# A change to a kernel

A Trainium2 kernel in raw Bass. Each change is traced through the code before it is run; then its result is given, and at the end why.

## The inputs

The reference program's inputs, by name, type and shape:

~~~text
L0_attn_hidden_states: float32 [16, 256, 128]
L0_attn_Wq: float32 [128, 128]
L0_attn_bq: float32 [128]
L0_attn_Wk: float32 [128, 128]
L0_attn_bk: float32 [128]
L0_attn_Wv: float32 [128, 128]
L0_attn_bv: float32 [128]
L0_attn_W1: float32 [128, 128]
L0_attn_b1: float32 [128]
L0_attn_W2: float32 [128, 16]
L0_attn_b2: float32 [16]
L0_ffn_router_w: float32 [32, 128]
L0_ffn_router_bias: float32 [32]
L0_ffn_gate_w: float32 [32, 128, 128]
L0_ffn_up_w: float32 [32, 128, 128]
L0_ffn_down_w: float32 [32, 128, 128]
L0_ffn_sgate_w: float32 [512, 128]
L0_ffn_sup_w: float32 [512, 128]
L0_ffn_sdown_w: float32 [128, 512]
L1_attn_ln1_g: float32 [128]
L1_attn_ln1_b: float32 [128]
L1_attn_ln2_g: float32 [128]
L1_attn_ln2_b: float32 [128]
L1_attn_time_decay: float32 [128]
L1_attn_time_first: float32 [128]
L1_attn_time_mix_k: float32 [128]
L1_attn_time_mix_v: float32 [128]
L1_attn_time_mix_r: float32 [128]
L1_attn_att_Wk: float32 [128, 128]
L1_attn_att_Wv: float32 [128, 128]
L1_attn_att_Wr: float32 [128, 128]
L1_attn_att_Wo: float32 [128, 128]
L1_attn_cm_k: float32 [128]
L1_attn_cm_r: float32 [128]
L1_attn_ffn_Wk: float32 [512, 128]
L1_attn_ffn_Wr: float32 [128, 128]
L1_attn_ffn_Wv: float32 [128, 512]
L1_ffn_shared_w1: float32 [512, 128]
L1_ffn_shared_w2: float32 [128, 512]
L1_ffn_experts_w1: float32 [8, 512, 128]
L1_ffn_experts_w2: float32 [8, 128, 512]
L1_ffn_gate_w: float32 [8, 128]
~~~

## The kernel

This version passes the check below. Parts that the changes do not touch are left out, as marked.

~~~python
import itertools
from contextlib import ExitStack
import numpy as np
import concourse.bass as bass
from concourse import mybir
F32 = mybir.dt.float32
F32R = mybir.dt.float32r
BF16 = mybir.dt.bfloat16
I32 = mybir.dt.int32
ALU = mybir.AluOpType
ACT = mybir.ActivationFunctionType
AX = mybir.AxisListType
P = 128
NB, T = 16, 256
TILES = NB * T // P
GROUPS = 8
TPG = TILES // GROUPS
GW = TPG * P
BPG = GW // T
TPB = T // P
N = TILES * P
HEADS, HD = 16, 8
# ... lines 23 to 26 left out
HQ = 4
E0, K0, SH0 = 32, 4, 4
E1, K1, CH1 = 8, 2, 4
# ... lines 30 to 35 stand in the diff
STD_EPS = 1e-6
ROOT_SEED = 1597463007.0
ROOT_STEPS = 3
FROM = 1
# ... lines 40 to 42 left out
def at(tile, start, size=P):
    return tile[:, bass.ds(start, size)]
# ... lines 45 to 72 left out
class Chain:
    def __init__(self, eng, sem, base=0):
        self.eng, self.sem, self.base, self.n = eng, sem, base, 0
    def mark(self, ins):
        self.n += 1
        ins.then_inc(self.sem, 1)
    def wait(self):
        self.eng.wait_ge(self.sem, FROM + self.base + self.n)
    def link(self, ins):
        self.mark(ins)
        self.wait()
def build(nc, a, out):
    top = ExitStack()
    with top:
        def keep(name, cols, dt=F32, rows=P):
            return top.enter_context(nc.sbuf_tensor(name, [rows, cols], dt))
        ready, taken, spent = [], [], []
        def ready_semaphores(n):
            engines = (nc.sync, nc.scalar, nc.vector, nc.gpsimd, nc.tensor)
            for i in range(n):
                ready.append(nc.alloc_semaphore(f"ready_{next(serial)}"))
                engines[i % len(engines)].sem_inc(ready[-1], FROM)
# ... lines 95 to 98 left out
        def plain_semaphore(name):
            return nc.alloc_semaphore(f"{name}_{next(serial)}")
# ... lines 101 to 104 left out
        def renew_semaphores(pool):
            for x in spent:
                pool.sem_clear(x)
            for x in spent:
                pool.sem_inc(x, FROM)
        serial = itertools.count()
        ready_semaphores(124)
        x_tok = keep("x_tok", N)
        y_tok = keep("y_tok", N)
        h_tok = keep("h_tok", N)
        ident = keep("ident", P)
        ones = keep("ones", P)
        stats = keep("stats", TILES * 6)
        mean = keep("mean", TILES)
        rstd = keep("rstd", TILES)
        spread = keep("spread", TILES)
        root_tmp = keep("root_tmp", 2 * TILES)
        g_stats, g_mv = keep("g_stats", TPG * 6), keep("g_mv", TPG * 2)
        g_rstd, g_var = (keep(n, TPG) for n in ("g_rstd", "g_var"))
        scale_y1, shift_y1, shift_x1 = (keep(n, TILES) for n in ("scale_y1", "shift_y1", "shift_x1"))
# ... lines 125 to 132 stand in the diff
            c.mark(nc.vector.tensor_tensor(mean_, s[:, :, 1], s[:, :, 4], ALU.add))
            c.link(nc.vector.tensor_tensor(tmp_, s[:, :, 1], s[:, :, 4], ALU.subtract))
            c.mark(nc.vector.tensor_scalar(mean_, mean_, 0.5, None, ALU.mult))
# ... lines 136 to 173 left out
        def merged_root(c, st, mean_, rstd_, tmp_):
# ... lines 175 to 187 left out
        def group_stats(c, src, st):
# ... lines 189 to 195 left out
        def transposes(pe, src, banks, ready, done, evacuated, which):
            for g in which:
# ... lines 198 to 203 left out
                last.then_inc(done, 1)
        with ExitStack() as s:
            x_loaded = [semaphore("x_loaded") for _ in range(XPARTS)]
            made = semaphore("constants_made")
            with nc.Block() as block:
                @block.sync
                def _(sp):
                    per = NB // XPARTS
                    for i in range(XPARTS):
                        sp.dma_start(x_tok[:, i * per * T:(i + 1) * per * T].rearrange("p (b u c) -> p b u c", u=TPB, c=P),
# ... lines 214 to 219 left out
                @block.gpsimd
                def _(pool):
                    nc.gpsimd.memset(ident[:, :], 0.0).then_inc(made, 1)
# ... lines 223 to 228 stand in the diff
            c_in = {n: c_weights.enter_context(nc.sbuf_tensor("c_" + n, [P, a[n].shape[1]], F32)) for n in RWKV_IN}
            routed(nc, a, locals(), 0)
            phase_over()
# ... lines 232 to 234 left out
def attention0(nc, a, env):
    x_tok, y_tok, h_tok = env["x_tok"], env["y_tok"], env["h_tok"]
    ident, ones = env["ident"], env["ones"]
    phase = ExitStack()
    with phase:
# ... lines 240 to 250 left out
        pick_made, rows_cleared = env["plain_semaphore"]("pick_made"), env["plain_semaphore"]("rows_cleared")
        with ExitStack() as s:
            def tb(name, cols, dt=F32, rows=P):
                return s.enter_context(nc.sbuf_tensor(name, [rows, cols], dt))
# ... lines 255 to 262 left out
            h_fm = tb("h_fm", N)
# ... lines 264 to 269 left out
            weights, cleared = sem("weights"), sem("w2_cleared")
# ... lines 271 to 274 left out
            qk_ps, qk_sb, turned_ps, turned_sb = map(sem, ("qk_ps", "qk_sb", "turned_ps", "turned_sb"))
            up_ps = {x: sem(f"up_{x}_ps") for x in "qk"}
# ... lines 277 to 281 left out
            NQ, GPH, HT = LO // 2, GROUPS // 2, TILES // 2
# ... lines 283 to 285 left out
            with nc.Block() as block:
                @block.sync
                def _(sp):
                    for n in w:
                        sp.dma_start(w[n][:, :], a[n]).then_inc(weights, 16)
                    for n in b:
                        sp.dma_start(b[n][:, :], a[n]).then_inc(weights, 16)
                    for i, n in enumerate("qk"):
                        sp.dma_start(w_qk[:, i * P:(i + 1) * P], a["W" + n]).then_inc(weights, 16)
                        sp.dma_start(b_qk[:, i * P:(i + 1) * P],
                                     a["b" + n].rearrange("c o -> o c").partition_broadcast(P)).then_inc(weights, 16)
                    sp.wait_ge(cleared, FROM + 4)
                    for r in range(2):
                        sp.dma_start(w2[:, r * HR:r * HR + HEADS], a["W2"]).then_inc(weights, 16)
# ... lines 300 to 308 stand in the diff
                    nc.gpsimd.memset(b2[:, :], 0.0).then_inc(cleared, 1)
                    pool.wait_ge(cleared, FROM + 2)
                    nc.gpsimd.memset(part_weight[0:P // 2, :], 1.0).then_inc(cleared, 1)
                    nc.gpsimd.memset(part_weight[P // 2:P, :], 0.5).then_inc(cleared, 1)
                @block.tensor
                def _(pe):
                    env["transposes"](pe, h_tok, ps[6:8], rows_ready, fm_ps, fm_sb, range(GPH))
                    pe.wait_ge(weights, FROM + WLOADS * 16)
                    hf = h_fm[:, :].rearrange("p (b t l) -> p l b t", t=HI, l=LO)
# ... lines 318 to 343 left out
                    def step(g, u):
                        if not is_at(g, GROUPS):
# ... lines 346 to 348 left out
                            for x in "qk":
                                pe.wait_ge(up_sb[x], FROM + g)
                                nc.tensor.matmul(up[x][:, :], w["W1"][:, :], at(rows_fm[x], g * GW, GW),
                                                 start=True, stop=True).then_inc(up_ps[x], 1)
# ... lines 353 to 367 left out
                def _(act):
# ... lines 369 to 389 left out
                    for g in range(GROUPS):
# ... lines 391 to 393 left out
                        nc.scalar.activation(v_fm[:, :], ps[2][:, :], ACT.Identity,
                                             bias=b["bv"][:, :]).then_inc(v_sb, 1)
                        for x in "qk":
                            act.wait_ge(up_ps[x], FROM + g + 1)
                            act.wait_ge(pr_ps[x], FROM + g)
                            nc.scalar.activation(gelu[x][:, :], up[x][:, :], ACT.Gelu,
                                                 bias=b["b1"][:, :]).then_inc(up_sb[x], 1)
# ... lines 401 to 403 left out
                def _(dve):
                    c = Chain(dve, self_done)
                    mean, rstd, spread = env["mean"], env["rstd"], env["spread"]
# ... lines 407 to 459 left out
                    steps = 2 + 2 * BPG
# ... lines 461 to 495 left out
        with ExitStack() as s:
            def tb(name, cols, dt=F32, rows=P):
                return s.enter_context(nc.sbuf_tensor(name, [rows, cols], dt))
# ... lines 499 to 529 left out
            HT = TILES // 2
# ... lines 531 to 539 left out
            with nc.Block() as block:
# ... lines 541 to 652 left out
                def _(act):
# ... lines 654 to 699 left out
                    for t in range(ACT_TILES):
                        nc.scalar.activation(h_tok[:, t * P:(t + 1) * P], x_tok[:, t * P:(t + 1) * P], ACT.Identity,
                                             bias=shift_x[:, t:t + 1], scale=rstd[:, t:t + 1]).then_inc(front_normed, 1)
# ... lines 703 to 783 left out
                def _(pe):
# ... lines 785 to 806 left out
                    def spread_q(b_, quad):
                        on_dve = quad < QS // 2
                        done, read = (q_ps_dve, masks_dve) if on_dve else (q_ps_act, masks_act)
# ... lines 810 to 860 left out
def routed(nc, a, env, layer):
    x_tok, y_tok, h_tok, ident = (env[n] for n in ("x_tok", "y_tok", "h_tok", "ident"))
    stats, mean, rstd, spread = (env[n] for n in ("stats", "mean", "rstd", "spread"))
    gated = layer == 0
    E, K, SH, WE = ((E0, K0, SH0, WE0), (E1, K1, CH1, WE1))[layer]
    pre = f"e{layer}_"
    LW = E + 8
    NP, PT, GPP = 2, TILES // 2, GROUPS // 2
    PE_COLS = PT * E
    JT = -(-(K * PT + E - 1) // TPG) * TPG
    JQ = JT // TPG
# ... lines 872 to 889 stand in the diff
    with ExitStack() as s:
        def tb(name, cols, dt=F32, rows=P):
            return s.enter_context(nc.sbuf_tensor(pre + name, [rows, cols], dt))
        def bank(name, n=1):
            return s.enter_context(nc.psum_tensor(pre + "ps_" + name, [P, n * GW], F32))
        SPLIT = (("sgate0", SH * P), ("sup0", SH * P)) if gated else (("sw1", SH * P),)
        w_hi = {n: tb(n + "_hi", c, F32R) for n, c in SPLIT}
        w_lo = {n: tb(n + "_lo", c, F32R) for n, c in SPLIT}
        w_down = tb("w_down", SH * P)
        w_all = tb("w_all", E * WE)
        router, bias = tb("router", E), tb("bias", E) if gated else None
        scale_y, shift_y, shift_x = env["scale_y1"], env["shift_y1"], env["shift_x1"]
        ADDED, SCALED, NORMED = GPP, 2, GPP if gated else 2
# ... lines 903 to 907 left out
        count, padded, ends, base = (tb(n, E) for n in ("count", "padded", "ends", "base"))
        upto = tb("upto", PE_COLS)
        tile_start, below, owner = tb("tile_start", 1), tb("below", E), tb("owner", 1)
        gates, places = tb("gates", TILES * E), tb("places", TILES * E)
        place8 = tb("place8", TILES * 8)
        rows_of = env["rows_of0"] if gated else tb("rows_of", TILES * K, I32)
        tile_cols = tb("tile_cols", NP * JT, I32, rows=1)
# ... lines 915 to 937 stand in the diff
        B = best[:, :].rearrange("p (t e) -> p t e", e=8)
        C = chosen[:, :].rearrange("p (t e) -> p t e", e=8)
# ... lines 940 to 951 left out
        small, big, staged = map(sem, ("small", "big", "staged"))
        hi_made, lo_made, constants = map(sem, ("hi_made", "lo_made", "constants"))
        y_scaled, y_normed, x_added, x_scaled = map(sem, ("y_scaled", "y_normed", "x_added", "x_scaled"))
        stats_own, root_own, hi_sb, table_read = map(sem, ("stats_own", "root_own", "hi_sb", "table_read"))
        h_ready, fm_ps, fm_sb, lo_sb, logit_ps, logit_sb = map(
            sem, ("h_ready", "fm_ps", "fm_sb", "lo_sb", "logit_ps", "logit_sb"))
        shifted, exped, mask_ready, counted, summed, ranked, placed, owner_ready, owner_ps = map(
            sem, ("shifted", "exped", "mask_ready", "counted", "summed", "ranked", "placed", "owner_ready", "owner_ps"))
        dve_own, gate_ps, up_ps, silu_ready, hidden_ready, sum_ps, sum_out = map(
            sem, ("dve_own", "gate_ps", "up_ps", "silu_ready", "hidden_ready", "sum_ps", "sum_out"))
        scattered = [plain(f"scattered{i}") for i in range(3)]
        loaded = [sem(f"loaded{i}") for i in range(XB)]
        stored = [sem(f"stored{i}") for i in range(YB)]
        gathered = [plain(f"gathered{i}") for i in range(GB)]
        x_ps, x_sb, first_ps, t_silu, t_hidden, h_ps, h_sb, y_ps, y_sb = map(
            sem, ("x_ps", "x_sb", "first_ps", "t_silu", "t_hidden", "h_ps", "h_sb", "y_ps", "y_sb"))
        combined, own = sem("combined"), sem("own")
        c_loaded = sem("c_loaded") if gated else None
        normed, x_ready = sem("normed"), sem("x_ready")
# ... lines 971 to 973 left out
        def bank_x(n):
            return ring[(3 * (n - TURN_X) + 1) % 4] if gated else ps_x[0]
# ... lines 976 to 979 left out
        def tile(x, t):
            return x[:, t * P:(t + 1) * P]
        def group(x, g):
            return x[:, g * GW:(g + 1) * GW]
        with nc.Block() as block:
            @block.sync
            def _(sp):
                sp.dma_start(router[:, :], a["router" if gated else "gate_w1"]).then_inc(small, 16)
# ... lines 988 to 994 stand in the diff
                    sp.dma_start(w_all[:, i * WC:(i + 1) * WC],
                                 a["w0" if gated else "w1"][:, i * WC:(i + 1) * WC]).then_inc(big, 16)
                if gated:
                    for n in RWKV_IN:
                        sp.dma_start(env["c_in"][n][:, :], a[n]).then_inc(c_loaded, 16)
                sp.wait_ge(lo_made, FROM + len(SPLIT))
                def load(n):
                    part, q = divmod(n, JQ)
                    if q == 0:
                        last = (part + 1) * PT * K // 2 - 1
                        for pair in range(last - 2, last + 1):
# ... lines 1006 to 1025 stand in the diff
                                     group(x_tok, g).rearrange("p (b u c) -> p b u c", u=TPB, c=P)).then_inc(
                                         x_stats_done, 16)
                    sp.wait_ge(x_stats_done, FROM + 16 * GROUPS)
                else:
                    for i in range(YB):
                        sp.wait_ge(stored[i], FROM + 16 * ((QUADS - 1 - i) // YB + 1))
                    sp.wait_ge(c_loaded, FROM + 16 * len(RWKV_IN))
            @block.gpsimd
            def _(pool):
# ... lines 1035 to 1037 left out
                flow3 = flow[:, :].rearrange("p (e t) -> p e t", t=PT)
                nc.gpsimd.memset(flow3[:, :, 0:1], 0.0).then_inc(constants, 1)
                nc.gpsimd.memset(flow3[:, :, 1:PT], 1.0).then_inc(constants, 1)
                nc.gpsimd.iota(tile_start[:, 0:1], pattern=[[P * P, 1]], base=0, channel_multiplier=P,
                               allow_small_or_imprecise_dtypes=True).then_inc(constants, 1)
                pool.wait_ge(constants, FROM + 6)
                nc.gpsimd.affine_select(out=later[:, :], in_=later[:, :], compare_op=ALU.is_ge, fill=0.0, base=0,
# ... lines 1045 to 1081 stand in the diff
                    if g >= NORMED:
                        pe.wait_ge(h_ready, FROM + g + 1 - NORMED)
                    pe.wait_ge(fm_sb, FROM + g)
                    for t in range(TPG):
                        last = nc.tensor.transpose(ps_t[:, t * P:(t + 1) * P], tile(h_tok, g * TPG + t), ident[:, :])
                    last.then_inc(fm_ps, 1)
                def route(g):
# ... lines 1089 to 1098 left out
                    last.then_inc(logit_ps, 1)
# ... lines 1100 to 1108 left out
                def owners(part):
                    pe.wait_ge(owner_ready, FROM + part + 1)
                    nc.tensor.matmul(ps_l[0:1, 0:P], owner[:, :], ident[:, :], start=True, stop=True).then_inc(owner_ps, 1)
# ... lines 1112 to 1116 left out
                def shared_first(n):
# ... lines 1118 to 1120 left out
                    if i == 0:
                        pe.wait_ge(lo_sb, FROM + g + 1)
                    pe.wait_ge(hidden_ready, FROM + max(n - 1, 0))
                    if gated:
                        products(ps_gu[n % 2][:, 0:GW], "sgate0", i * P, g).then_inc(gate_ps, 1)
                        products(ps_gu[n % 2][:, GW:2 * GW], "sup0", i * P, g).then_inc(up_ps, 1)
                    else:
                        products(ps_up[n % 2][:, :], "sw1", i * P, g).then_inc(up_ps, 1)
# ... lines 1129 to 1169 left out
                cols = [[pe.alloc_register(f"{pre}col{i}_{t}") for t in range(TPG)] for i in range(4)]
                top = (E - 1) * WE
                def turn_x(q):
                    pe.wait_ge(loaded[q % XB], FROM + 16 * (q // XB + 1))
                    if gated:
                        pe.wait_ge(y_sb if q == JQ else h_sb, FROM + (q if q == JQ else max(q - TURN_X - TURN_H, 0)))
                    else:
# ... lines 1177 to 1183 stand in the diff
                    pe.wait_ge(x_sb, FROM + n + 1)
                    pe.wait_ge(t_hidden, FROM + max(n - 1, 0))
                    for t in range(TPG):
# ... lines 1187 to 1191 left out
                def turn_h(n):
                    pe.wait_ge(t_hidden, FROM + n + 1)
                    pe.wait_ge(y_sb, FROM + max(n + TURN_H - 1 - DOWN, 0))
# ... lines 1195 to 1198 left out
                def down(n):
                    pe.wait_ge(h_sb, FROM + n + 1)
                    pe.wait_ge(x_sb, FROM + min(n + DOWN + TURN_X, (n // JQ + 1) * JQ))
# ... lines 1202 to 1230 left out
                def down_wide(n):
                    q, t = divmod(n, TPG)
                    pe.wait_ge(h_sb, FROM + n + 1)
                    if t == 0:
                        pe.wait_ge(y_sb, FROM + max(q - 1, 0))
# ... lines 1236 to 1265 left out
            def combine_slot(n):
# ... lines 1267 to 1272 left out
            def _(act):
                def norm_y(g):
                    act.wait_ge(y_scaled, FROM + 1)
                    for t in range(g * TPG, (g + 1) * TPG):
                        last = nc.scalar.activation(tile(y_tok, t), tile(y_tok, t), ACT.Identity,
                                                    bias=shift_y[:, t:t + 1], scale=scale_y[:, t:t + 1])
                    last.then_inc(y_normed, 1)
                def norm_x(g):
                    if g // 2 >= SCALED:
                        act.wait_ge(x_scaled, FROM + g // 2 + 1 - SCALED)
                    for t in range(g * TPG, (g + 1) * TPG):
                        last = nc.scalar.activation(tile(h_tok, t), tile(x_tok, t), ACT.Identity,
                                                    bias=shift_x[:, t:t + 1], scale=rstd[:, t:t + 1])
# ... lines 1286 to 1294 stand in the diff
                    dst = G[:, part * PT:(part + 1) * PT]
                    nc.scalar.activation(dst, dst, ACT.Exp).then_inc(exped, 1)
                def shared(n):
# ... lines 1298 to 1301 left out
                    else:
                        act.wait_ge(up_ps, FROM + n + 1)
# ... lines 1304 to 1373 left out
                def y_out(q):
                    act.wait_ge(y_ps, FROM + q + 1)
                    if q >= YB:
                        act.wait_ge(stored[q % YB], FROM + 16 * (q // YB))
                    nc.scalar.activation(y_rows[q % YB][:, :], bank_y(q)[:, :], ACT.Copy).then_inc(y_sb, 1)
                for first, end in RUNS if gated else ():
                    for q in range(first, first + TURN_X):
                        x_out(q)
                    for n in range(first, end + DOWN):
# ... lines 1383 to 1388 left out
                        if n - DOWN >= first:
# ... lines 1390 to 1392 left out
                for n in range(0 if gated else QUADS * TPG + TURN_H):
                    if n < QUADS * TPG:
                        silu_out(n)
                    if n >= TURN_H:
# ... lines 1397 to 1402 stand in the diff
                cs, cr = Chain(dve, stats_own), Chain(dve, root_own)
                def add_x(g):
                    dve.wait_ge(y_normed, FROM + g + 1 - ADDED)
                    nc.vector.tensor_tensor(group(x_tok, g), group(x_tok, g), group(y_tok, g), ALU.add).then_inc(x_added, 1)
                    yield
                    dve.wait_ge(x_added, FROM + g + 1 - ADDED)
                    for t in range(g * TPG, (g + 1) * TPG):
                        cs.mark(nc.vector.bn_stats(stats[:, t * 6:t * 6 + 6], tile(x_tok, t)))
                        yield
                def x_scales(pair):
                    t0, t1 = 2 * pair * TPG, 2 * (pair + 1) * TPG
                    own_var, own_tmp = rstd[:, t0:t1], spread[:, t0:t1]
                    cs.wait()
                    yield from env["merge_steps"](cr, stats[:, t0 * 6:t1 * 6], mean[:, t0:t1], own_var, own_tmp, P // 2)
# ... lines 1417 to 1419 left out
                    yield from env["inverse_root_steps"](cr, rstd[:, t0:t1], own_tmp, env["root_tmp"][:, t0:t1])
                    nc.vector.scalar_tensor_tensor(shift_x[:, t0:t1], mean[:, t0:t1], -1.0, rstd[:, t0:t1], ALU.mult,
                                                   ALU.mult).then_inc(x_scaled, 1)
                def adds(*which):
                    for g in which:
# ... lines 1425 to 1430 stand in the diff
                    low = w_low[:, e * CH1 * P:(e + 1) * CH1 * P]
                    if e == 0:
                        dve.wait_ge(big, FROM + 16 * 5)
# ... lines 1434 to 1438 left out
                def logits_in(part):
                    dve.wait_ge(logit_ps, FROM + (part + 1) * GPP)
                    src = ps_l[:, 0:PE_COLS].rearrange("p (t e) -> p t e", e=E)
                    if gated:
                        ins = nc.vector.tensor_tensor(L[:, :, 0:E], src, bias[:, :].unsqueeze(1).broadcast_to([P, PT, E]),
                                                      ALU.add)
                    else:
                        ins = nc.vector.tensor_copy(L[:, :, 0:E], src)
                    ins.then_inc(logit_sb, 1)
                    dve.wait_ge(logit_sb, FROM + part + 1)
                def choose(part):
                    t0, t1 = part * PT, (part + 1) * PT
# ... lines 1451 to 1458 left out
                    first = B[:, :, 0:1].broadcast_to([P, PT, E])
                    nc.vector.tensor_tensor(g, L[:, :, 0:E], first, ALU.subtract).then_inc(shifted, 1)
# ... lines 1461 to 1467 left out
                    dve.sem_inc(mask_ready, 1)
# ... lines 1469 to 1488 left out
                def place(part):
                    t0, t1 = part * PT, (part + 1) * PT
# ... lines 1491 to 1511 left out
                def weigh(part):
                    t0, t1 = part * PT, (part + 1) * PT
# ... lines 1514 to 1531 left out
                t0 = ADDED * TPG
# ... lines 1533 to 1605 left out
                        split_up(g - 1)
                    split_up(E - 1)
                shared_out(GROUPS - 1)
# ... lines 1609 to 1624 stand in the diff
                def residual(g):
                    y = group(y_tok, g)
                    dve.wait_ge(combined, FROM + (g + 1) * TPG)
                    g_stats, g_mv, g_rstd = env["g_stats"], env["g_mv"], env["g_rstd"]
                    env["group_stats"](cn, y, g_stats)
# ... lines 1630 to 1639 left out
                    nc.vector.tensor_tensor(group(x_tok, g), group(x_tok, g), y, ALU.add).then_inc(x_ready, 1)
                    if gated:
                        yield
                        dve.wait_ge(x_ready, FROM + g + 1)
                        for t in range(g * TPG, (g + 1) * TPG):
                            nc.vector.bn_stats(stats[:, t * 6:t * 6 + 6], tile(x_tok, t)).then_inc(x_stats_done, 1)
                            if t % 2:
                                yield
                def advance(steps):
                    while residuals and steps != 0:
                        if next(residuals[0], residuals) is residuals:
                            residuals.pop()
                        elif steps:
                            steps -= 1
                def hidden_out(n):
                    dve.wait_ge(t_silu, FROM + n + 1)
                    nc.vector.tensor_tensor(
# ... lines 1657 to 1663 stand in the diff
                                            ALU.subtract).then_inc(x_rest, 1)
# ... lines 1665 to 1671 stand in the diff
                if not gated:
                    x_rest_out(0)
                for n in range(steps):
                    if gated:
                        if n < QUADS:
# ... lines 1677 to 1680 left out
                    if not gated:
                        if n % TPG == 2 and n // TPG + 1 < QUADS:
                            x_rest_out(n // TPG + 1)
                        advance(4)
                    if n % (1 if gated else 4) == 0:
# ... lines 1686 to 1698 stand in the diff
    g_stats, g_mv, g_rstd, g_var = (env[n] for n in ("g_stats", "g_mv", "g_rstd", "g_var"))
    W1T = T + 1
    KINDS = 4
    names = ("k", "v", "r")
    with ExitStack() as s:
        def tb(name, cols, dt=F32, rows=P):
            return s.enter_context(nc.sbuf_tensor("c_" + name, [rows, cols], dt))
# ... lines 1706 to 1711 left out
        sem = lambda n: env["semaphore"]("c_" + n)
# ... lines 1713 to 1718 left out
        rstd, scale1 = roots[:, 0:TILES], roots[:, TILES:2 * TILES]
# ... lines 1720 to 1736 left out
        GPP, PT, GB = GROUPS // 2, TILES // 2, 2 * TPG
        rows_of0, weight0 = env["rows_of0"], env["weight0"]
        got = [tb(f"got{i}", K0 * P) for i in range(GB)]
# ... lines 1740 to 1742 left out
        gathered = [env["plain_semaphore"](f"c_gathered{i}") for i in range(GB)]
        combined, tail_own, t_scaled, t_normed = map(sem, ("combined", "tail_own", "t_scaled", "t_normed"))
        shared2, rests_made, weights_made = map(sem, ("shared2", "rests_made", "weights_made"))
        FEEDS = ("cm_k", "cm_r")
        loaded, derived, chain0, scaled1 = map(sem, ("loaded", "derived", "chain0", "scaled1"))
# ... lines 1748 to 1761 left out
        def group(x, g):
            return x[:, g * GW:(g + 1) * GW]
        def tile(x, g, t):
            return x[:, (g * TPG + t) * P:(g * TPG + t + 1) * P]
# ... lines 1766 to 2204 left out
    first = f("L1_ffn_experts_w1").transpose(2, 0, 1)
# ... lines 2206 to 2218 left out
~~~

## The check

Each version is built for the chip and then run in the instruction-level simulator with its race detector on. The run must end, and the outputs must be finite and agree with the reference within bounds. A version can fail by a data race, a semaphore race, a deadlock, NaN or inf, wrong values, a read of memory that it has not written, or a refusal by the build. The simulator fills memory that was never written with NaN and refuses most reads of bytes that still belong to an earlier tile. The race detector takes semaphore waits and drains, with what follows from them, as order. Queue order serves between TensorE's matmuls and transposes, except in the row-tile case below; on another engine it does not order a compute instruction's write after an earlier compute instruction's read, whatever the distance. It also counts as data races, when nothing orders them, two engines on one PSUM bank and 32-partition quadrant, reads included; two matmuls from different row tiles of one tiling mode into one bank and quadrant; and two Pool instructions in which different Q7 cores both read or both write the same 16 partitions, the cores being counted from each operand's start partition. A wait on an engine's compute instruction covers its earlier compute instructions. Most reads of SBUF or PSUM bytes last written under another tensor's name are refused, padding included.

## Change 1, to the kernel above

~~~diff
--- before.py
+++ after.py
@@ -30,6 +30,7 @@
 ROWS0 = -(-(K0 * TILES // 2 + E0 - 1) // TPG) * GW
 ROWS1 = -(-(K1 * TILES // 2 + E1 - 1) // TPG) * GW
 CH_RWKV = 4
+ID = 2
 RWKV_IN = ("ln1_g", "ln1_b", "ln2_g", "ln2_b", "time_decay", "time_first", "time_mix_k", "time_mix_v", "time_mix_r",
            "cm_k", "cm_r", "att_Wk", "att_Wv", "att_Wr", "att_Wo", "ffn_Wr")
 LN_EPS = 1e-5
@@ -125,8 +126,9 @@
         rows_of0, weight0 = keep("rows_of0", TILES * K0, I32), keep("weight0", K0 * TILES)
         ys0 = nc.dram_tensor("e0_ys1", (ROWS0, P), F32, kind="Internal").ap()
         zeros = keep("zeros", P)
-        sorted_rows = [[nc.dram_tensor(f"e{layer}_xs{i}", (n, P), F32, kind="Internal").ap() for i in range(2)]
-                       for layer, n in enumerate((ROWS0, ROWS1))]
+        spare_ids = keep("spare_ids", 2 * ROWS1 // P * ID, I32)
+        sorted_rows = [[nc.dram_tensor(f"e{layer}_xs{i}", (n, w), F32, kind="Internal").ap() for i in range(2)]
+                       for layer, (n, w) in enumerate(((ROWS0, P), (ROWS1, P + ID)))]
         rows_cleared = [nc.alloc_semaphore(f"e{layer}_rows_cleared") for layer in range(2)]
         def merge_stats(c, st, mean_, var_, tmp_, count):
             s = st.rearrange("p (t s) -> p t s", s=6)
@@ -223,6 +225,8 @@
                     pool.wait_ge(made, FROM + 1)
                     nc.gpsimd.affine_select(out=ident[:, :], in_=ident[:, :], compare_op=ALU.not_equal,
                                             fill=1.0, base=0, pattern=[[-1, P]], channel_multiplier=1)
+                    nc.gpsimd.iota(spare_ids[:, :].rearrange("p (n i) -> p n i", i=ID), pattern=[[1, 2 * ROWS1 // P], [0, ID]],
+                                   base=N * K1, channel_multiplier=2 * ROWS1 // P)
         attention0(nc, a, locals())
         phase_over()
         with ExitStack() as c_weights:
@@ -300,9 +304,14 @@
                         sp.dma_start(b2[r * HR:r * HR + HEADS, :], a["b2"]).then_inc(weights, 16)
                     for rows, done in zip(env["sorted_rows"], env["rows_cleared"]):
                         for x in rows:
-                            sp.dma_start(x.rearrange("(p n) c -> p n c", p=P),
+                            sp.dma_start(x[:, 0:P].rearrange("(p n) c -> p n c", p=P),
                                          env["zeros"][:, :].unsqueeze(1).broadcast_to([P, x.shape[0] // P, P])).then_inc(
                                              done, 16)
+                    n = ROWS1 // P
+                    for i, x in enumerate(env["sorted_rows"][1]):
+                        sp.dma_start(x[:, P:P + ID].bitcast(I32).rearrange("(p n) c -> p n c", p=P),
+                                     env["spare_ids"][:, i * n * ID:(i + 1) * n * ID].rearrange(
+                                         "p (n c) -> p n c", c=ID)).then_inc(env["rows_cleared"][1], 16)
                 @block.gpsimd
                 def _(pool):
                     nc.gpsimd.memset(w2[:, :], 0.0).then_inc(cleared, 1)
@@ -872,18 +881,21 @@
     QUADS = NP * JQ
     ROWS = JT * P
     SU = GROUPS * SH
-    XB, YB, GB, LAG = 4, 4, 4 if gated else 5, 9 if gated else 6
+    XB, YB, GB, LAG = 4, 4, 4 if gated else 3, 9
     TURN_X, TURN_H, DOWN = 2, 2, 3 if gated else 4
     BEHIND = 2
     TURN_AT = (4, 6, 9, 11) if gated else (9, 12, 15, 18)
     AT_TOTALS, AT_RANKS, AT_OWNERS = (20, 22, 24) if gated else (23, 26, 29)
     xs, cleared = env["sorted_rows"][layer], env["rows_cleared"][layer]
     assert ROWS == (ROWS0, ROWS1)[layer]
-    ys = [nc.dram_tensor(f"{pre}ys{i}", (ROWS, P), F32, kind="Internal").ap() for i in range(1 if gated else NP)]
     if gated:
         assert ROWS == ROWS0
-        ys.append(env["ys0"])
-    OVER = NP - 1 if gated else NP
+        ys = [nc.dram_tensor(f"{pre}ys0", (ROWS, P), F32, kind="Internal").ap(), env["ys0"]]
+        OVER = NP - 1
+    else:
+        ys_tok = nc.dram_tensor(f"{pre}ys_tok", (N * K + NP * ROWS, P), F32, kind="Internal").ap()
+    RW = P if gated else P + ID
+    IN_BEHIND = dict(zip(range(GPP + 2), ((0, 8), (8, 16), (16, 20), (20, 24), (24, 28), (28, 32))))
     RUNS = ((0, JQ), (JQ, QUADS)) if gated else ((0, QUADS),)
     sem = lambda n: env["semaphore"](pre + n)
     plain = lambda n: env["plain_semaphore"](pre + n)
@@ -915,23 +927,31 @@
         pick, weight = tb("pick", PE_COLS), env["weight0"] if gated else tb("weight", K * TILES)
         HB, TB = 4, 2 if gated else 3
         hidden, h_turned = ([tb(f"{n}{i}", GW) for i in range(k)] for n, k in (("hidden", HB), ("h_turned", TB)))
-        x_rows = [tb(f"x_rows{i}", GW) for i in range(XB)]
+        x_rows = [tb(f"x_rows{i}", TPG * RW) for i in range(XB)]
         w_stage = x_rows[:len(SPLIT)]
-        OWN = 4 if gated else GROUPS
+        OWN = 4
         h_hi, h_lo = ([tb(f"{n}{i}", GW, F32R) for i in range(OWN)] for n in ("h_hi", "h_lo"))
         h_fm = [tb(f"h_fm{i}", GW) for i in range(OWN)]
         with ExitStack() as lent:
             def early(name, dt=F32):
                 return [lent.enter_context(nc.sbuf_tensor(f"{pre}{name}{g}", [P, GW], dt)) for g in range(OWN, GROUPS)]
-            h_hi, h_lo, h_fm = h_hi + early("h_hi", F32R), h_lo + early("h_lo", F32R), h_fm + early("h_fm")
+            if gated:
+                h_hi, h_lo, h_fm = h_hi + early("h_hi", F32R), h_lo + early("h_lo", F32R), h_fm + early("h_fm")
+            else:
+                h_hi, h_lo, h_fm = 2 * h_hi, 2 * h_lo, 2 * h_fm
         y_rows = [tb(f"y_rows{i}", GW) for i in range(YB)]
-        got = [tb(f"got{i}", K * P) for i in range(GB)]
+        got = [tb(f"got{i}", (1 if gated else TPG) * K * P) for i in range(GB)]
         if gated:
             x_turned = [tb(f"x_turned{i}", GW) for i in range(2)]
         else:
             x_hi, x_lo = ([tb(f"{n}{i}", GW, F32R) for i in range(2)] for n in ("x_hi", "x_lo"))
             w_low = tb("w_low", E * CH1 * P, F32R)
             low_cols = tb("low_cols", NP * JT, I32, rows=1)
+            h_ids, out_ids = tb("h_ids", PT * K * RW), tb("out_ids", QUADS * TPG, I32)
+            h_ids3 = h_ids[:, :].rearrange("p (t k c) -> p t k c", k=K, c=RW)
+            ids_made, ids_kept, rows_first, h_free = map(sem, ("ids_made", "ids_kept", "rows_first", "h_free"))
+            rows_second = [sem(f"rows_second{i}") for i in range(GPP)]
+            tail_scaled, tail_normed, tail_own = map(sem, ("tail_scaled", "tail_normed", "tail_own"))
             up_rounded, up_lo, up_made, x_rest = map(sem, ("up_rounded", "up_lo", "up_made", "x_rest"))
         L = logits[:, :].rearrange("p (t e) -> p t e", e=LW)
         R = left[:, :].rearrange("p (t e) -> p t e", e=LW)
@@ -988,7 +1008,15 @@
                 if gated:
                     sp.dma_start(bias[:, :], a["router_bias"].partition_broadcast(P)).then_inc(small, 16)
                 for i, (n, c) in enumerate(SPLIT):
-                    sp.dma_start(w_stage[i][:, :], a[n]).then_inc(staged, 16)
+                    sp.dma_start(w_stage[i][:, 0:c], a[n]).then_inc(staged, 16)
+                def with_ids(g, done):
+                    t0 = g % GPP * TPG
+                    for k in range(K):
+                        sp.dma_start(h_ids3[:, t0:t0 + TPG, k, 0:P],
+                                     group(h_tok, g).rearrange("p (t c) -> p t c", c=P)).then_inc(done, 16)
+                if not gated:
+                    for g in range(GPP):
+                        with_ids(g, rows_first)
                 sp.dma_start(w_down[:, :], a["sdown0" if gated else "sw2"]).then_inc(big, 16)
                 WC = E // 4 * WE
                 for i in range(4):
@@ -1006,20 +1034,43 @@
                             sp.wait_ge(scattered[pair % 3], 32 * (pair // 3 + 1))
                     if n >= XB:
                         sp.wait_ge(x_ps, FROM + n - XB + 1)
-                    sp.dma_start(x_rows[n % XB][:, :].rearrange("p (t c) -> p t c", c=P),
+                        if not gated:
+                            sp.wait_ge(ids_kept, FROM + n - XB + 1)
+                    sp.dma_start(x_rows[n % XB][:, :].rearrange("p (t c) -> p t c", c=RW),
                                  xs[part][q * GW:(q + 1) * GW].rearrange("(t p) c -> p t c", p=P)).then_inc(
                                      loaded[n % XB], 16)
                 def store(m):
                     sp.wait_ge(y_sb, FROM + m + 1)
                     sp.dma_start(ys[m // JQ][m % JQ * GW:(m % JQ + 1) * GW].rearrange("(t p) c -> p t c", p=P),
                                  y_rows[m % YB][:, :].rearrange("p (t c) -> p t c", c=P)).then_inc(stored[m % YB], 16)
-                for first, end in RUNS:
+                def load_group(g):
+                    part = g // GPP
+                    if g % GPP == 0:
+                        for i in range(YB):
+                            sp.wait_ge(stored[i], FROM + 16 * TPG * (((part + 1) * JQ - 1 - i) // YB + 1))
+                    if g >= GB:
+                        sp.wait_ge(combined, FROM + (g - GB + 1) * TPG)
+                    sp.dma_start(got[g % GB][:, :].rearrange("p (t c) -> p t c", c=K * P),
+                                 ys_tok[g * GW * K:(g + 1) * GW * K].rearrange("(t p k) c -> p t (k c)", p=P, k=K)).then_inc(
+                                     gathered[g % GB], 16)
+                for first, end in RUNS if gated else ():
                     for n in range(first, end + LAG):
                         if n < end:
                             load(n)
                         if n - LAG >= first:
                             store(n - LAG)
                 if not gated:
+                    for n in range(QUADS):
+                        load(n)
+                        if n == XB - 1:
+                            sp.wait_ge(h_free, FROM + 1)
+                            for j in range(GPP):
+                                sp.wait_ge(h_ready, FROM + GPP + j + 1 - NORMED)
+                                with_ids(GPP + j, rows_second[j])
+                        if JQ + 5 <= n < JQ + 5 + GPP:
+                            load_group(n - JQ - 5)
+                    for g in range(GPP, GROUPS):
+                        load_group(g)
                     for g in range(GROUPS):
                         sp.wait_ge(x_ready, FROM + g + 1)
                         sp.dma_start(env["out"][g * BPG:(g + 1) * BPG].rearrange("b (u p) c -> p b u c", p=P),
@@ -1045,37 +1096,74 @@
                                         pattern=[[-1, P]], channel_multiplier=1).then_inc(constants, 1)
                 for i, (n, c) in enumerate(SPLIT):
                     pool.wait_ge(staged, FROM + 16 * len(SPLIT))
-                    nc.gpsimd.tensor_copy(w_hi[n][:, :], w_stage[i][:, :]).then_inc(hi_made, 1)
+                    nc.gpsimd.tensor_copy(w_hi[n][:, :], w_stage[i][:, 0:c]).then_inc(hi_made, 1)
                     pool.wait_ge(hi_made, FROM + i + 1)
-                    nc.gpsimd.tensor_tensor(w_lo[n][:, :], w_stage[i][:, :], w_hi[n][:, :].bitcast(F32),
+                    nc.gpsimd.tensor_tensor(w_lo[n][:, :], w_stage[i][:, 0:c], w_hi[n][:, :].bitcast(F32),
                                             ALU.subtract).then_inc(lo_made, 1)
                 if gated:
                     env["renew_semaphores"](pool)
-                pool.wait_ge(cleared, 16 * NP)
+                else:
+                    nc.gpsimd.memset(h_ids3[:, :, :, P:RW], 0.0).then_inc(ids_made, 1)
+                    pool.wait_ge(ids_made, FROM + 1)
+                def token_ids(part):
+                    nc.gpsimd.iota(h_ids3[:, :, :, P].bitcast(I32), pattern=[[P * K, PT], [1, K]], base=part * PT * P * K,
+                                   channel_multiplier=K).then_inc(ids_made, 1)
+                if not gated:
+                    token_ids(0)
+                pool.wait_ge(cleared, 16 * NP * (1 if gated else 2))
                 def pair_landed(pair):
                     if pair >= 0:
                         pool.wait_ge(scattered[pair % 3], 32 * (pair // 3 + 1))
-                for part in range(NP):
-                    pool.wait_ge(placed, FROM + part + 1)
-                    for t in range(part * PT, (part + 1) * PT):
-                        for k in range(K):
+                def scatter(part, first, end):
+                    for j in range(part * PT * K + first, part * PT * K + end):
+                        t, k = divmod(j, K)
+                        rows = tile(h_tok, t) if gated else h_ids3[:, t % PT, k]
+                        nc.gpsimd.indirect_dma_start(
+                            out=xs[part], out_offset=bass.IndirectOffsetOnAxis(ap=rows_of[:, j:j + 1], axis=0),
+                            in_=rows, in_offset=None).then_inc(scattered[j // 2 % 3], 16)
+                        if j % 2:
+                            pair_landed(j // 2 - 1)
+                if gated:
+                    for part in range(NP):
+                        pool.wait_ge(placed, FROM + part + 1)
+                        scatter(part, 0, PT * K)
+                    for part in range(OVER):
+                        last = (part + 1) * JQ
+                        for i in range(YB):
+                            pool.wait_ge(stored[i], FROM + 16 * ((last - 1 - i) // YB + 1))
+                        for t in range(part * PT, (part + 1) * PT):
+                            if t >= GB:
+                                pool.wait_ge(combined, FROM + t - GB + 1)
+                            for k in range(K):
+                                nc.gpsimd.indirect_dma_start(
+                                    out=got[t % GB][:, k * P:(k + 1) * P], out_offset=None, in_=ys[part],
+                                    in_offset=bass.IndirectOffsetOnAxis(ap=rows_of[:, t * K + k:t * K + k + 1],
+                                                                        axis=0)).then_inc(gathered[t % GB], 16)
+                else:
+                    pool.wait_ge(ids_made, FROM + 2)
+                    pool.wait_ge(rows_first, FROM + 16 * GPP * K)
+                    pool.wait_ge(placed, FROM + 1)
+                    scatter(0, 0, PT * K)
+                    pair_landed(PT * K // 2 - 1)
+                    token_ids(1)
+                    pool.wait_ge(ids_made, FROM + 3)
+                    pool.sem_inc(h_free, 1)
+                    pool.wait_ge(placed, FROM + 2)
+                    for q in range(QUADS):
+                        if q in IN_BEHIND:
+                            first, end = IN_BEHIND[q]
+                            for j in range(first // (TPG * K), -(-end // (TPG * K))):
+                                pool.wait_ge(rows_second[j], FROM + 16 * K)
+                            scatter(1, first, end)
+                        pool.wait_ge(ids_kept, FROM + q + 1)
+                        pool.wait_ge(y_sb, FROM + q + 1)
+                        if q:
+                            pool.wait_ge(stored[(q - 1) % YB], FROM + 16 * TPG * ((q - 1) // YB + 1))
+                        for t in range(TPG):
+                            i = q * TPG + t
                             nc.gpsimd.indirect_dma_start(
-                                out=xs[part], out_offset=bass.IndirectOffsetOnAxis(ap=rows_of[:, t * K + k:t * K + k + 1], axis=0),
-                                in_=tile(h_tok, t), in_offset=None).then_inc(
-                                    scattered[(t * K + k) // 2 % 3], 16)
-                            if k % 2:
-                                pair_landed((t * K + k) // 2 - 1)
-                for part in range(OVER):
-                    last = (part + 1) * JQ
-                    for i in range(YB):
-                        pool.wait_ge(stored[i], FROM + 16 * ((last - 1 - i) // YB + 1))
-                    for t in range(part * PT, (part + 1) * PT):
-                        if t >= GB:
-                            pool.wait_ge(combined, FROM + t - GB + 1)
-                        for k in range(K):
-                            nc.gpsimd.indirect_dma_start(
-                                out=got[t % GB][:, k * P:(k + 1) * P], out_offset=None, in_=ys[part],
-                                in_offset=bass.IndirectOffsetOnAxis(ap=rows_of[:, t * K + k:t * K + k + 1], axis=0)).then_inc(gathered[t % GB], 16)
+                                out=ys_tok, out_offset=bass.IndirectOffsetOnAxis(ap=out_ids[:, i:i + 1], axis=0),
+                                in_=tile(y_rows[q % YB], t), in_offset=None).then_inc(stored[q % YB], 16)
             @block.tensor
             def _(pe):
                 def turn(g):
@@ -1177,7 +1265,7 @@
                         pe.wait_ge(x_rest, FROM + q)
                     for t in range(TPG):
                         o = slice(t * P, (t + 1) * P)
-                        last = nc.tensor.transpose(bank_x(q)[:, o], x_rows[q % XB][:, o], ident[:, :])
+                        last = nc.tensor.transpose(bank_x(q)[:, o], x_rows[q % XB][:, t * RW:t * RW + P], ident[:, :])
                     last.then_inc(x_ps, 1)
                 def gate_up(n):
                     pe.reg_load(cols[n % 4], tile_cols[0:1, n * TPG:(n + 1) * TPG])
@@ -1286,9 +1374,14 @@
                     last.then_inc(h_ready, 1)
                 def turned(g):
                     act.wait_ge(fm_ps, FROM + g + 1)
+                    if not gated and g >= OWN:
+                        act.wait_ge(logit_ps, FROM + g - OWN + 1)
+                        act.wait_ge(lo_sb, FROM + g - OWN + 1)
                     nc.scalar.activation(h_fm[g][:, :], ps_t[:, :], ACT.Copy).then_inc(fm_sb, 1)
                 def high(g):
                     act.wait_ge(fm_sb, FROM + g + 1)
+                    if not gated and g >= OWN:
+                        act.wait_ge(up_ps, FROM + SH * (g - OWN + 1))
                     nc.scalar.activation(h_hi[g][:, :], h_fm[g][:, :], ACT.Copy).then_inc(hi_sb, 1)
                 def exps(part):
                     act.wait_ge(shifted, FROM + part + 1)
@@ -1397,6 +1490,13 @@
                         h_out(n - TURN_H)
                     if n % TPG == 1 and n // TPG + 1 < QUADS:
                         x_out(n // TPG + 1)
+                if not gated:
+                    act.wait_ge(tail_scaled, FROM + 1)
+                    for g in range(GPP, GROUPS, 2):
+                        for t in range(g * TPG, (g + 1) * TPG):
+                            last = nc.scalar.activation(tile(y_tok, t), tile(y_tok, t), ACT.Identity,
+                                                        bias=shift_x[:, t:t + 1], scale=rstd[:, t:t + 1])
+                        last.then_inc(tail_normed, 1)
             @block.vector
             def _(dve):
                 c = Chain(dve, dve_own)
@@ -1425,6 +1525,8 @@
                         yield from add_x(g)
                 def split(g):
                     dve.wait_ge(hi_sb, FROM + g + 1)
+                    if not gated and g >= OWN:
+                        dve.wait_ge(up_ps, FROM + SH * (g - OWN + 1))
                     nc.vector.tensor_tensor(h_lo[g][:, :], h_fm[g][:, :], h_hi[g][:, :].bitcast(F32),
                                             ALU.subtract).then_inc(lo_sb, 1)
                 def split_up(e):
@@ -1609,16 +1711,22 @@
                 weights = itertools.chain(weigh(0), weigh(1))
                 cc = Chain(dve, own)
                 def combine(t):
-                    dve.wait_ge(gathered[t % GB], 16 * K * (t // GB + 1))
+                    if gated:
+                        dve.wait_ge(gathered[t % GB], 16 * K * (t // GB + 1))
+                        rows = got[t % GB]
+                    else:
+                        g, o = t // TPG, t % TPG * K * P
+                        dve.wait_ge(gathered[g % GB], 16 * (g // GB + 1))
+                        rows = got[g % GB][:, o:o + K * P]
                     y = tile(y_tok, t)
                     for k in range(K):
-                        ins = nc.vector.scalar_tensor_tensor(y, got[t % GB][:, k * P:(k + 1) * P],
+                        ins = nc.vector.scalar_tensor_tensor(y, rows[:, k * P:(k + 1) * P],
                                                              weight[:, k * TILES + t:k * TILES + t + 1], y,
                                                              ALU.mult, ALU.add)
                         if k < K - 1:
                             cc.link(ins)
                     ins.then_inc(combined, 1)
-                    if t % TPG == TPG - 1:
+                    if t % TPG == TPG - 1 and (gated or t < PT):
                         advance(None)
                         residuals.append(residual(t // TPG))
                 cn, residuals = Chain(dve, normed), []
@@ -1657,7 +1765,13 @@
                         hidden[n % HB][:, :].rearrange("p (t c) -> p t c", c=P),
                         ps_gu[n % 2][:, :].rearrange("p (t c) -> p t c", c=2 * P)[:, :, P:2 * P],
                         hidden[n % HB][:, :].rearrange("p (t c) -> p t c", c=P), ALU.mult).then_inc(t_hidden, 1)
+                def keep_ids(q):
+                    dve.wait_ge(loaded[q % XB], FROM + 16 * (q // XB + 1))
+                    nc.vector.tensor_copy(out_ids[:, q * TPG:(q + 1) * TPG],
+                                          x_rows[q % XB][:, :].rearrange("p (t c) -> p t c", c=RW)[:, :, P].bitcast(
+                                              I32)).then_inc(ids_kept, 1)
                 def x_rest_out(q):
+                    keep_ids(q)
                     dve.wait_ge(x_sb, FROM + q + 1)
                     dve.wait_ge(first_ps, FROM + max(q - 1, 0) * TPG)
                     nc.vector.tensor_tensor(x_lo[q % 2][:, :], bank_x(q)[:, :], x_hi[q % 2][:, :].bitcast(F32),
@@ -1665,7 +1779,7 @@
                 def y_out(q):
                     dve.wait_ge(y_ps, FROM + (q + 1) * TPG)
                     if q >= YB:
-                        dve.wait_ge(stored[q % YB], FROM + 16 * (q // YB))
+                        dve.wait_ge(stored[q % YB], FROM + 16 * TPG * (q // YB))
                     nc.vector.tensor_copy(y_rows[q % YB][:, :], bank_y(q)[:, :]).then_inc(y_sb, 1)
                 dve.wait_ge(sum_out, FROM + GROUPS)
                 steps = QUADS + DOWN if gated else QUADS * TPG + DOWN
@@ -1686,13 +1800,35 @@
                         next(weights, None)
                     if combine_slot(n) is not None:
                         combine(combine_slot(n))
-                late = [t for t in range(OVER * PT) if t not in map(combine_slot, range(steps))]
+                late = [t for t in range(PT) if t not in map(combine_slot, range(steps))]
                 for t in late:
                     combine(t)
                     advance(None)
                 advance(None)
                 if gated:
                     dve.wait_ge(x_stats_done, FROM + PT)
+                else:
+                    tail = slice(PT, TILES)
+                    cl = Chain(dve, tail_own)
+                    for g in range(GPP, GROUPS):
+                        for t in range(g * TPG, (g + 1) * TPG):
+                            combine(t)
+                        dve.wait_ge(combined, FROM + (g + 1) * TPG)
+                        env["group_stats"](cl, group(y_tok, g), stats[:, g * TPG * 6:(g + 1) * TPG * 6])
+                    cl.wait()
+                    env["merged_root"](cl, stats[:, PT * 6:TILES * 6], mean[:, tail], rstd[:, tail], spread[:, tail])
+                    nc.vector.scalar_tensor_tensor(shift_x[:, tail], mean[:, tail], -1.0, rstd[:, tail], ALU.mult,
+                                                   ALU.mult).then_inc(tail_scaled, 1)
+                    dve.wait_ge(tail_scaled, FROM + 1)
+                    for i, g in enumerate(range(GPP, GROUPS, 2)):
+                        for t in range((g + 1) * TPG, (g + 2) * TPG):
+                            cl.mark(nc.vector.tensor_scalar(tile(y_tok, t), tile(y_tok, t), rstd[:, t:t + 1],
+                                                            shift_x[:, t:t + 1], ALU.mult, ALU.add))
+                        dve.wait_ge(tail_normed, FROM + i + 1)
+                        nc.vector.tensor_tensor(group(x_tok, g), group(x_tok, g), group(y_tok, g), ALU.add).then_inc(x_ready, 1)
+                        cl.wait()
+                        nc.vector.tensor_tensor(group(x_tok, g + 1), group(x_tok, g + 1), group(y_tok, g + 1),
+                                                ALU.add).then_inc(x_ready, 1)
 def rwkv(nc, a, env):
     x_tok, y_tok, h_tok, ident = env["x_tok"], env["y_tok"], env["h_tok"], env["ident"]
     stats, mean, spread, root_tmp = (env[n] for n in ("stats", "mean", "spread", "root_tmp"))
~~~

### Trace

1. The diff, hunk by hunk.
- Constants: `ID = 2`.
- `build`: new SBUF tile `spare_ids` (I32); layer-1 `sorted_rows` widen to `P + ID` = 130 columns.
- First block, Pool: a new `iota` into `spare_ids`, with no `then_inc`.
- `attention0`, SP: clearing limited to `x[:, 0:P]`; two new DMAs from `spare_ids` into columns 128:130, on `rows_cleared[1]`.
- `routed` constants: layer 1 gets `GB` 3, DRAM `ys_tok`, `RW` 130, `IN_BEHIND`.
- Tiles: `x_rows` of `TPG * RW`; `OWN` 4 with `h_hi`, `h_lo`, `h_fm` reused modulo 4; larger `got`; `h_ids`, `out_ids`; new semaphores.
- SP: `w_stage[i][:, 0:c]`; `with_ids` copies `h_tok` into `h_ids3`.
- SP: `load` waits on `ids_kept`; new `load_group`; new layer-1 loop.
- Pool: memset and `token_ids` into `h_ids3`; scatter from `h_ids3`; output scatter to `ys_tok` on `stored`.
- PE: transpose slice with stride `RW`.
- ACT: waits in `turned` and `high`; tail normalisation.
- DVE: wait in `split`; `combine` by group; `keep_ids`; `y_out` count times `TPG`; tail block.

2. Numbers for layer 1. TILES 32, TPG 4, GW 512, PT 16, GPP 4, K 2, E 8, SH 4. JT = ceil(39/4)·4 = 40, JQ 10, QUADS 20, ROWS 5120, NORMED 2. `ROWS1` = ceil(39/4)·512 = 5120, in agreement with the assert.

3. `spare_ids`. It has 2·40·2 = 160 columns. The value is 8192 + 80p + n for n below 80, at most 8192 + 10160 + 79 = 18431. `ys_tok` has 8192 + 10240 = 18432 rows, so the spare indices are in bounds and unique. The reader is an SP DMA in a later block of `attention0`. The iota has no semaphore of its own; the block end orders it, as it does `ident`; that mechanism is not printed. The iota writes different bytes from the `affine_select` before it, both from partition 0. `rows_cleared[1]` now receives 2 + 2 DMAs, 64 in all, and `pool.wait_ge(cleared, 16 * NP * (1 if gated else 2))` asks for 64.

4. The first `with_ids` calls. SP issues
`if not gated: for g in range(GPP): with_ids(g, rows_first)`
directly after the router DMA and the `w_stage` DMA. Each call reads `group(h_tok, g)` for g = 0, 1, 2, 3, twice each. No `sp.wait_ge` stands before them in the printed SP program: the first wait on that engine is `sp.wait_ge(lo_made, FROM + len(SPLIT))`, after the weight loads.

5. Who writes `h_tok` groups 0 to 3 in this block? `norm_x(g)` on ScalarE writes `tile(h_tok, t)` and ends with `last.then_inc(h_ready, 1)`. With `ADDED, SCALED, NORMED = GPP, 2, GPP if gated else 2`, layer 1 has NORMED = 2. The PE line `if g >= NORMED: pe.wait_ge(h_ready, FROM + g + 1 - NORMED)` shows the split: groups 0 and 1 arrive normalised from the earlier phase, while groups 2 to 7 are normalised inside this block. PE waits for `h_ready` at FROM + 1 for g = 2 and FROM + 2 for g = 3. In `norm_x`, g = 2 and 3 give g // 2 = 1 < SCALED, so these writes need no `x_scaled` wait. The call sites of `norm_x` are left out, but six increments of `h_ready` are required by PE's wait at g = 7, which fixes groups 2 to 7.

6. Is the DMA read of groups 2 and 3 ordered with those writes? The later copy in the same diff carries the guard: `sp.wait_ge(h_ready, FROM + GPP + j + 1 - NORMED)` before `with_ids(GPP + j, rows_second[j])`, giving FROM + 3 to FROM + 6. The first four calls carry nothing of the kind. In the other direction ScalarE never waits on `rows_first`; only Pool does. The Trainium skill, in "Trainium Architecture — The Big Picture", states that engines run in parallel and are ordered only through semaphores. So the DMA read of columns 1024:2048 of `h_tok` and the ScalarE write of the same columns are unordered on every schedule. In the old code Pool read `tile(h_tok, t)` only after `placed`, which follows from PE's `h_ready` waits; moving the read to SP dropped that chain. This is a data race at the start of layer 1.

7. `h_ids` id columns. The memset of columns 128:130 gives `ids_made` FROM + 1 and is waited on; `token_ids(0)` gives FROM + 2, waited before the scatter. `with_ids` writes only columns 0:128, disjoint from these. Token ids run t·256 + 2p + k plus part·4096, at most 8191, matching the `(t p k)` view in `load_group`.

8. Reuse of `h_ids` for part 1. Part 0 has 32 scatters, pairs 0 to 15; each odd j waits for the previous pair, and `pair_landed(15)` waits for `scattered[0]` at 32·6 = 192 (pairs 0, 3, …, 15). Then `token_ids(1)`, the wait at FROM + 3, and `h_free`. SP waits on `h_free` before overwriting. `rows_second[j]` expects 16·2. `IN_BEHIND` at q = 2 covers 16:20 and waits on j = 2; q = 5 covers 28:32 and waits on j = 3. These counts close the reuse.

9. Output scatter and `stored`. Each quad adds 4·16 = 64 to `stored[q % 4]`. `y_out(4)` waits for FROM + 64. `load_group(0)` waits for slots 0 to 3 at 64·3, 64·3, 64·2, 64·2, which are quads 8, 9, 6, 7; `load_group(4)` waits for 64·5 on each. The closing SP wait still uses 16·5 = 80, a value inside a batch of four DMAs; it comes after the waits at 320, and it is in any case later than step 6.

10. Progress. `load(n)` waits on `ids_kept` at n − 3, produced by `keep_ids(n − 4)`, which needs only `load(n − 4)`. `load(10)` needs pairs 29 to 31, issued at Pool's q = 5, which needs `y_sb` at 5; loads up to 9 precede it. `load_group(3)` at n = 18 waits on `combined` at 4; `combine_slot` is left out, so that point stays open.

11. Reuse of `h_fm`, `h_hi`, `h_lo`. `turned(4)` waits on `logit_ps` and `lo_sb` at FROM + 1; `high(4)` and `split(4)` wait on `up_ps` at FROM + 4, the four `shared_first` products of group 0. The PE and ACT issue orders are left out, so a cycle cannot be tested.

12. Space. `h_ids` adds 16640 B, `got` grows from 5120 to 12288 B, `spare_ids` 640 B, `out_ids` 320 B, `x_rows` 128 B; twelve 2 KiB tiles, 24576 B, go. The net is +319 B or so, and the total cannot be formed from the printed lines.

13. Weighing. The build shows no printed refusal; the net growth is small. Layer 0 keeps its behaviour. The unguarded read of `h_tok` groups 2 and 3 against `norm_x(2)` and `norm_x(3)` holds on every schedule and occurs at the start of layer 1, ahead of the open points of steps 9 to 11. The run is expected to stop on a data race.

Verdict before the run: it fails with a data race (chance of passing: 6 in 100).

### Result

The version failed with a data race.

~~~text
RaceCondition: Single-core race (core 0)
READ(h_tok) without proper synchronization with prior op WRITE(h_tok) which is Activation instruction #1051, but this READ is only synchronized with Activation instructions through #1050. The current op is SDMA packets on HWDGE queue of SP (qSPDynamicHW) engines 0,1,2,3,4,5,6,7,8,9,10,11,12,13,14,15 (#151 on engine 0).
Prior Instruction I-18819 : ACT Activation out=[dt.float32@h_tok_set+1024:[[4096, 128], [1, 128]]] in=[dt.float32@x_tok_set+1024:[[4096, 128], [1, 128]], dt.float32@shift_x1_set+8:[[32, 128], [1, 1]], dt.float32@rstd_set+8:[[32, 128], [1, 1]], 0] func=ActivationFunctionType.Identity 
Current Instruction I-12812 :  SP DMACopy out=[dt.float32@e1_h_ids_set+2080:[[4160, 128], [260, 4], [1, 128]]] in=[dt.float32@h_tok_set+1024:[[4096, 128], [128, 4], [1, 128]]] queue=qSPDynamicHW mode=Copy oob_is_err=True cce_op=AluOpType.bypass single_packet=False ant_dge_precooked=False  update:S[ready_3]+=16
~~~

## Trying a fix

Step 6 found this. The SP read starts at h_tok column 1024, so g = 2; ACT #1051, with bias column 8, is tile 8 of norm_x(2), while SP is ordered only through #1050. Group 3 needs the same cure. Waiting after the weight loads delays none of them.

~~~diff
--- before.py
+++ after.py
@@ -1015,7 +1015,4 @@
                         sp.dma_start(h_ids3[:, t0:t0 + TPG, k, 0:P],
                                      group(h_tok, g).rearrange("p (t c) -> p t c", c=P)).then_inc(done, 16)
-                if not gated:
-                    for g in range(GPP):
-                        with_ids(g, rows_first)
                 sp.dma_start(w_down[:, :], a["sdown0" if gated else "sw2"]).then_inc(big, 16)
                 WC = E // 4 * WE
@@ -1026,4 +1023,9 @@
                     for n in RWKV_IN:
                         sp.dma_start(env["c_in"][n][:, :], a[n]).then_inc(c_loaded, 16)
+                if not gated:
+                    for g in range(GPP):
+                        if g >= NORMED:
+                            sp.wait_ge(h_ready, FROM + g + 1 - NORMED)
+                        with_ids(g, rows_first)
                 sp.wait_ge(lo_made, FROM + len(SPLIT))
                 def load(n):
~~~

The waits at FROM + 1 and FROM + 2 put the writes of groups 2 and 3 before their copies, and rows_first still totals 16 * GPP * K. All staged and big loads are issued before these waits, so no weight is held back. No memory is added. The left-out engine orders around the shared h_fm buffers and combine_slot, and the concurrent use of ys_tok, could still hide a second fault; a pass is somewhat more likely. Chance of passing: 69 in 100.

The patched version stopped with an error in the simulator.

~~~text
RuntimeError: Attempt to update semaphore #156 ready_56 in software dma but it must start at 0 and instead its value is 1
~~~

### A second try, on top of the first

The first try's fault is gone: the race report on h_tok no longer appears, and another fault that it hid shows. A software DMA may update only a semaphore that starts at 0, while ready_56 holds 1, which is FROM. Of the printed Pool DMAs in layer 1, scattered is plain, but the new output scatter increments stored, made by sem; ready_56 is therefore likely stored[0]. The change moved those stores from SP to Pool and kept that kind. Stored has to be plain in layer 1, and its three waits, in load_group, in Pool's loop and in y_out on DVE, have to drop FROM. Its gathered has gone the other way, to SP DMAs; making it a ready semaphore, with FROM in combine, keeps the plain ones at seven against the old eight.

~~~diff
--- before.py
+++ after.py
@@ -982,6 +982,6 @@
         scattered = [plain(f"scattered{i}") for i in range(3)]
         loaded = [sem(f"loaded{i}") for i in range(XB)]
-        stored = [sem(f"stored{i}") for i in range(YB)]
-        gathered = [plain(f"gathered{i}") for i in range(GB)]
+        stored = [(sem if gated else plain)(f"stored{i}") for i in range(YB)]
+        gathered = [(plain if gated else sem)(f"gathered{i}") for i in range(GB)]
         x_ps, x_sb, first_ps, t_silu, t_hidden, h_ps, h_sb, y_ps, y_sb = map(
             sem, ("x_ps", "x_sb", "first_ps", "t_silu", "t_hidden", "h_ps", "h_sb", "y_ps", "y_sb"))
@@ -1050,5 +1050,5 @@
                     if g % GPP == 0:
                         for i in range(YB):
-                            sp.wait_ge(stored[i], FROM + 16 * TPG * (((part + 1) * JQ - 1 - i) // YB + 1))
+                            sp.wait_ge(stored[i], 16 * TPG * (((part + 1) * JQ - 1 - i) // YB + 1))
                     if g >= GB:
                         sp.wait_ge(combined, FROM + (g - GB + 1) * TPG)
@@ -1161,5 +1161,5 @@
                         pool.wait_ge(y_sb, FROM + q + 1)
                         if q:
-                            pool.wait_ge(stored[(q - 1) % YB], FROM + 16 * TPG * ((q - 1) // YB + 1))
+                            pool.wait_ge(stored[(q - 1) % YB], 16 * TPG * ((q - 1) // YB + 1))
                         for t in range(TPG):
                             i = q * TPG + t
@@ -1719,5 +1719,5 @@
                     else:
                         g, o = t // TPG, t % TPG * K * P
-                        dve.wait_ge(gathered[g % GB], 16 * (g // GB + 1))
+                        dve.wait_ge(gathered[g % GB], FROM + 16 * (g // GB + 1))
                         rows = got[g % GB][:, o:o + K * P]
                     y = tile(y_tok, t)
@@ -1782,5 +1782,5 @@
                     dve.wait_ge(y_ps, FROM + (q + 1) * TPG)
                     if q >= YB:
-                        dve.wait_ge(stored[q % YB], FROM + 16 * TPG * (q // YB))
+                        dve.wait_ge(stored[q % YB], 16 * TPG * (q // YB))
                     nc.vector.tensor_copy(y_rows[q % YB][:, :], bank_y(q)[:, :]).then_inc(y_sb, 1)
                 dve.wait_ge(sum_out, FROM + GROUPS)
~~~

Pool's software DMAs now touch only semaphores that start at 0, and every layer-1 wait on stored or gathered matches its start value, so no wait can end early or hang over FROM. Layer 0 keeps its kinds and counts. Layer 1 takes one ready semaphore fewer, net. What stays open lies past the stop: the output scatters beside load_group's reads of ys_tok, the tail, and combine_slot. The balance favours a pass. Chance of passing: 76 in 100.

The patched version passed the check.

The passing run confirms both repairs together, though not on a chip: the two `h_ready` waits order the copies, and `stored` starts at 0 for Pool's DMAs. It cures the faults and undoes nothing of the change. The copies of groups 0 and 1, which need no wait, are now issued after the weight loads. The switch of `gathered` was tested only with the rest, so its need is not proven.

## Why change 1 failed

Two rules decide the case. First, engines run in parallel and are ordered only by semaphores, as the Trainium skill has it in "Trainium Architecture — The Big Picture". Before the change, Pool read `tile(h_tok, t)` after `pool.wait_ge(placed, FROM + part + 1)`, which likely follows from PE's `h_ready` waits through lines partly left out. The change let SP's DMAs copy groups 2 and 3 with no wait on `h_ready`, while `norm_x` on ScalarE writes them in the same block. A chip would be harmed by this fault too: the DMA could copy stale rows into `h_ids` (not run).

Second, a DMA's semaphore must be 0 at its first DMA use, as the Trainium skill has it in "DMA: Bandwidth & Descriptors"; the simulator enforced this for a software DMA. Before the change, only SP's DMAs incremented `stored`, and the check passed with its start at `FROM`. What a chip does with the raised start was not run.

The trace in hindsight. Steps 5 and 6 decided the verdict. Step 9 counted the increments of `stored` but did not test its starting value, which was a second fault: with the race gone, the run stopped on a software DMA's semaphore, and the patched version passed with `stored` plain in layer 1.

Three steps hold errors that did not touch the verdict. Step 9 placed the closing SP wait on `stored` in layer 1 at 80, but that wait stands in the `else` of `if not gated`, beside the wait on `c_loaded`, and runs in layer 0 only. Step 10 put pairs 29 to 31 at Pool's q = 5, but pair 29 is entries 26 and 27 of part 1, issued at q = 4 (24:28). It also says that `keep_ids` needs only its load, but it stands behind DVE's earlier waits, such as, for every quad after the first, that of `x_rest_out` on `x_sb`. The terms of step 12 sum to +320 B, not +319 B. The runs met no space refusal.

Step 5 inferred the left-out call sites of `norm_x`; the first message confirms group 2. Steps 3, 10, 11 and 12 rested on left-out lines; the patched version keeps the code they examined apart from the waits, the place of the first copies and the semaphore kinds, and it met no race, deadlock or space refusal.

To carry over. When a read of a tile moves to another engine or DMA queue, list who writes each part of that tile in the same block and check that the new reader is ordered after that write, by a wait on the writer's semaphore or by a chain of waits that leads back to it, for every index written there, the first loop of calls included. When a DMA moves to Pool's queue, check also that the semaphore it increments starts at 0, and adjust every wait on it.
